# A change to a kernel

A Trainium2 kernel in Tile for eight cores. Each change is traced through the code before it is run; then its result is given, and at the end why.

## The reference

~~~python
import numpy as np
import jax
import jax.numpy as jnp
def _softmax(x, axis=-1):
    return jax.nn.softmax(x, axis=axis)
def _gelu(x):
    return jax.nn.gelu(x, approximate=True)
def _silu(x):
    return jax.nn.silu(x)
def _sigmoid(x):
    return jax.nn.sigmoid(x)
def _layernorm(x, axis=-1, eps=1e-05):
    m = jnp.mean(x, axis=axis, keepdims=True)
    v = jnp.var(x, axis=axis, keepdims=True)
    return (x - m) / jnp.sqrt(v + eps)
def _scatter_add(tgt, idx, src, axis=0):
    return tgt.at[idx].add(src)
def _segment_sum(src, seg, n):
    return jax.ops.segment_sum(src, seg, n)
kernel_name = 'mk_adj_resnorm_d1_adj_r2_649efa'
def setup_float32(seed: int=0):
    np.random.seed(seed)
    _w = jnp.asarray
    def _rec_inputs():
        import jax
        import jax.numpy as jnp
        _gk = jax.random.key(0)
        x = -0.000929 + 1 * jax.random.normal(jax.random.fold_in(_gk, 1), (8192, 128), jnp.float32)
        _w = (1.0 + jnp.arange(8192, dtype=jnp.float32)) ** (-0.5)
        _w = _w / _w.mean()
        _pij = jnp.clip(0.00195312 * _w[:, None] * _w[None, :], 0.0, 1.0)
        _a = jax.random.uniform(jax.random.fold_in(_gk, 2), (8192, 8192)) < _pij
        _af = _a.astype(jnp.float32)
        adj = _af
        return (x, adj)
    x, adj = _rec_inputs()
    def _L0_gnn_setup():
        import jax, jax.numpy as jnp
        import numpy as np
        N, IN_DIM, OUT_DIM, HEADS = (2048, 128, 128, 4)
        D_K = OUT_DIM // HEADS
        NEG_SLOPE = 0.2
        key = jax.random.key(0)
        k1, k2, k3, k4, k5 = jax.random.split(key, 5)
        H = jax.random.normal(k1, (N, IN_DIM), dtype=jnp.float32)
        A = jax.random.randint(k2, (N, N), 0, 2).astype(jnp.float32)
        W = jax.random.normal(k3, (OUT_DIM, IN_DIM), dtype=jnp.float32) * (1.0 / np.sqrt(IN_DIM))
        a_l = jax.random.normal(k4, (HEADS, D_K), dtype=jnp.float32) * 0.1
        a_r = jax.random.normal(k5, (HEADS, D_K), dtype=jnp.float32) * 0.1
        return {'H': H, 'A': A, 'W': W, 'a_l': a_l, 'a_r': a_r}
    _L0_gnn_all = _L0_gnn_setup()
    _L0_gnn_in = {k: v for k, v in _L0_gnn_all.items() if k in ('W', 'a_l', 'a_r')}
    del _L0_gnn_all
    return {'x': x, 'adj': adj, 'L0_gnn_W': _L0_gnn_in['W'], 'L0_gnn_a_l': _L0_gnn_in['a_l'], 'L0_gnn_a_r': _L0_gnn_in['a_r']}
def reference_float32(x, adj, L0_gnn_W, L0_gnn_a_l, L0_gnn_a_r):
    import jax
    import jax.numpy as jnp
    def _L0_gnn_ref(H, A, W, a_l, a_r):
        import jax, jax.numpy as jnp
        import numpy as np
        N, IN_DIM, OUT_DIM, HEADS = (2048, 128, 128, 4)
        D_K = OUT_DIM // HEADS
        NEG_SLOPE = 0.2
        n = H.shape[0]
        A_tilde = A + jnp.eye(n, dtype=A.dtype)
        mask = A_tilde > 0
        Wh = (H @ W.T).reshape(n, HEADS, D_K)
        score_l = jnp.einsum('nhd,hd->nh', Wh, a_l)
        score_r = jnp.einsum('nhd,hd->nh', Wh, a_r)
        e = score_l[:, :, None] + score_r.T[None, :, :]
        e = jnp.where(e >= 0, e, NEG_SLOPE * e)
        e = jnp.where(mask[:, None, :], e, -jnp.inf)
        alpha = jax.nn.softmax(e, axis=2)
        out = jnp.einsum('nhm,mhd->nhd', alpha, Wh).reshape(n, OUT_DIM)
        return jax.nn.elu(out)
    x = _layernorm(x + _L0_gnn_ref(x, adj, L0_gnn_W, L0_gnn_a_l, L0_gnn_a_r), axis=-1)
    return x
_drawn_inputs = setup_float32
def setup_float32(seed=0):
    import zlib
    import numpy as np
    out = dict(_drawn_inputs(seed))
    spreads = {}
    factors = {}
    for name, (base, spread) in spreads.items():
        noise = np.random.default_rng([zlib.crc32(name.encode()), seed]).standard_normal(out[name].shape)
        drawn = base * np.exp(spread * noise) if base else spread * noise
        out[name] = jnp.asarray(drawn.astype(out[name].dtype))
    for name, factor in factors.items():
        out[name] = (out[name] * factor).astype(out[name].dtype)
    return out
def setup_inputs():
    return {k: jnp.asarray(v).astype(jnp.bfloat16) for k, v in setup_float32(0).items()}
def reference(**inputs):
    out = reference_float32(**{k: v.astype(jnp.float32) for k, v in inputs.items()})
    return jax.tree.map(lambda v: v.astype(jnp.bfloat16), out)
~~~

## The kernel

This version passes the check below.

~~~python
from contextlib import ExitStack
import concourse.bass as bass
import concourse.tile as tile
from concourse import mybir
BF = mybir.dt.bfloat16
F32 = mybir.dt.float32
ALU = mybir.AluOpType
AF = mybir.ActivationFunctionType
PSUM = bass.MemoryType.PSUM
N = 8192
ROWS = 1024
NB = 8
H = 4
D = 32
DA = D + 1
BIG = 128.0
C_ROWS = 124
POOL_SHARE = 1.75
CHUNK = 13
KINDS = "DCDCDCDCDCDCD" * 5
NT = len(KINDS)
SHORT = 38
GROUPS = [(13 * q + a, 13 * q + b) for q in range(5) for a, b in ((0, 4), (4, 7), (7, 10), (10, 13))]
BUFS = {"raw": 10, "m": 6, "mc": 5, "pd": 4, "pp": 8, "pc": 10, "xt": 2, "w": 1}
def make_tiles():
    tiles = []
    j = 0
    for t, k in enumerate(KINDS):
        rows = C_ROWS if k == "C" else 128
        if t == SHORT:
            rows = N - sum(C_ROWS if q == "C" else 128 for q in KINDS) + 128
        tiles.append((j, rows))
        j += rows
    assert j == N and 0 < tiles[SHORT][1] <= 128 and KINDS[SHORT] == "D"
    return tiles
class Plan:
    LAT = 0.16
    def __init__(self, bufs, start):
        self.steps = []
        self.free = {k: [(0.0, i) for i in range(n)] for k, n in bufs.items()}
        self.start = start
    def add(self, eng, dur, due, deps, emit, acq=(), rel=(), ready=0.0, out_lat=None):
        s = dict(eng=eng, dur=dur, due=due, deps=[d for d in deps if d is not None], emit=emit,
                 acq=list(acq), rel=list(rel), ready=ready, end=None, lat=self.LAT if out_lat is None else out_lat)
        self.steps.append(s)
        return s
    def run(self):
        uses, held, freed = {}, {}, {}
        for s in self.steps:
            for key in s["rel"]:
                uses[key] = uses.get(key, 0) + 1
        engines = {}
        for i, s in enumerate(self.steps):
            s["n"] = i
            engines.setdefault(s["eng"], []).append(s)
        now = {e: self.start.get(e, 0.0) for e in engines}
        order = []
        left = len(self.steps)
        while left:
            e = min((e for e in engines if engines[e]), key=lambda q: now[q])
            t = now[e]
            best, soon = None, None
            for s in engines[e]:
                r = s["ready"]
                for d in s["deps"]:
                    if d["end"] is None:
                        r = None
                        break
                    r = max(r, d["end"] + (d["lat"] if d["eng"] != e else 0.0))
                if r is None:
                    continue
                for key in s["acq"]:
                    fl = self.free[key[0]]
                    if not fl:
                        r = None
                        break
                    r = max(r, min(fl)[0])
                if r is None:
                    continue
                if r <= t + 1e-9:
                    if best is None or (s["due"], s["n"]) < (best["due"], best["n"]):
                        best = s
                elif soon is None or r < soon:
                    soon = r
            if best is None:
                later = [now[q] for q in engines if q != e and engines[q] and now[q] > t]
                same = [q for q in engines if q != e and engines[q] and now[q] == t]
                nxt = min(later) if later else None
                if soon is not None:
                    nxt = soon if nxt is None else min(nxt, soon)
                if same and (nxt is None or True):
                    nxt = (t + 0.005) if nxt is None else min(nxt, t + 0.005)
                assert nxt is not None, "plan is stuck"
                assert t < 400, "plan is stuck"
                now[e] = max(nxt, t + 0.001)
                continue
            s = best
            for key in s["acq"]:
                fl = self.free[key[0]]
                b = min(fl)
                fl.remove(b)
                held[key] = b[1]
            s["begin"] = t
            s["end"] = now[e] = t + s["dur"]
            for key in s["rel"]:
                uses[key] -= 1
                freed[key] = max(freed.get(key, 0.0), s["end"])
                if uses[key] == 0:
                    self.free[key[0]].append((freed[key] + s["lat"], held[key]))
            engines[e].remove(s)
            order.append(s)
            left -= 1
        order.sort(key=lambda s: (s["begin"], s["n"]))
        self.held = held
        return order
def input_shard_spec():
    return {"adj": (("core_a", "core_b", "hbm"), None)}
def kernel(tc: tile.TileContext, ins: dict, outs: list) -> None:
    nc = tc.nc
    x, adj, W, a_l, a_r = (
        ins["x"], ins["adj"], ins["L0_gnn_W"], ins["L0_gnn_a_l"], ins["L0_gnn_a_r"],
    )
    out = outs[0]
    tiles = make_tiles()
    c_tiles = [t for t in range(NT) if KINDS[t] == "C"]
    c_index = {t: i for i, t in enumerate(c_tiles)}
    ET = mybir.EngineType
    with ExitStack() as es:
        cst = es.enter_context(tc.tile_pool(name="cst", bufs=1))
        psp = es.enter_context(tc.tile_pool(name="psp", bufs=1, space=PSUM))
        es.enter_context(
            tc.manual_schedule(engines={ET.PE, ET.Activation, ET.DVE, ET.Pool, ET.SP})
        )
        pid = nc.sync.partition_id()
        def ctile(shape, dt, name):
            return cst.tile(shape, dt, name=name)
        buf = {
            "raw": [ctile([128, ROWS], BF, f"raw{i}") for i in range(BUFS["raw"])],
            "m": [ctile([128, ROWS], BF, f"m{i}") for i in range(BUFS["m"])],
            "mc": [ctile([128, ROWS], BF, f"mc{i}") for i in range(BUFS["mc"])],
            "pd": [ctile([128, 3, ROWS], BF, f"pd{i}") for i in range(BUFS["pd"])],
            "pp": [ctile([128, ROWS], BF, f"pp{i}") for i in range(BUFS["pp"])],
            "pc": [ctile([128, ROWS], BF, f"pc{i}") for i in range(BUFS["pc"])],
            "xt": [psp.tile([128, ROWS], F32, name=f"xt{i}") for i in range(BUFS["xt"])],
            "w": [psp.tile([128, 512], F32, name=f"w{i}") for i in range(BUFS["w"])],
        }
        acc = [psp.tile([128, 512], F32, name=f"acc{b}") for b in range(3)]
        WT = ctile([128, 128], BF, "WT")
        xoT = ctile([128, ROWS], BF, "xoT")
        xT = ctile([128, N], BF, "xT")
        Wn = ctile([128, 128], BF, "Wn")
        acol = ctile([128, 2], BF, "acol")
        xown = ctile([128, NB, 128], BF, "xown")
        dgb = ctile([128, NB, 128], BF, "dgb")
        def load_x(q):
            nc.sync.dma_start_transpose(
                xT[:, q * 2048 : (q + 1) * 2048].rearrange("p (a f) -> p a f", a=1),
                x[q * 2048 : (q + 1) * 2048, :],
            )
        nc.scalar.dma_start(out=Wn[:], in_=W[:, :])
        nc.scalar.dma_start(out=acol[:, 0:1], in_=a_l[:, :].rearrange("h (d o) -> (h d) o", o=1))
        nc.gpsimd.dma_start(out=acol[:, 1:2], in_=a_r[:, :].rearrange("h (d o) -> (h d) o", o=1))
        nc.scalar.preload_act_table_set("natural_log_exp_and_others")
        load_x(0)
        nc.sync.dma_start_transpose(
            xoT[:].rearrange("p (a f) -> p a f", a=1), x[bass.ds(pid * ROWS, ROWS), :]
        )
        nc.sync.dma_start_transpose(WT[:].rearrange("p (a f) -> p a f", a=1), W[:, :])
        hm = ctile([128, H], F32, "hm")
        nc.vector.memset(hm[:], 0.0)
        for h in range(H):
            nc.vector.memset(hm[h * D : (h + 1) * D, h : h + 1], 1.0)
        epsc = ctile([128, 1], F32, "epsc")
        nc.vector.memset(epsc[:], 1e-5)
        ident = ctile([128, 128], BF, "ident")
        sel = ctile([128, H, 128], BF, "sel")
        nc.gpsimd.memset(sel[:], 0.0)
        nc.gpsimd.affine_select(
            out=sel[:], in_=sel[:], compare_op=ALU.not_equal, fill=1.0,
            base=-C_ROWS, pattern=[[-1, H], [0, 128]], channel_multiplier=1,
        )
        nc.gpsimd.affine_select(
            out=sel[:, :, 0:C_ROWS], in_=sel[:, :, 0:C_ROWS], compare_op=ALU.not_equal, fill=BIG,
            base=0, pattern=[[0, H], [-1, C_ROWS]], channel_multiplier=1,
        )
        nc.gpsimd.memset(ident[:], 0.0)
        nc.gpsimd.affine_select(
            out=ident[:], in_=ident[:], compare_op=ALU.not_equal, fill=1.0,
            base=0, pattern=[[-1, 128]], channel_multiplier=1,
        )
        Aext = ctile([128, 8], BF, "Aext")
        nc.vector.tensor_scalar(out=Aext[:, 0:4], in0=hm[:], scalar1=acol[:, 0:1], scalar2=None, op0=ALU.mult)
        nc.vector.tensor_scalar(out=Aext[:, 4:8], in0=hm[:], scalar1=acol[:, 1:2], scalar2=None, op0=ALU.mult)
        wv = buf["w"][0]
        nc.tensor.matmul(wv[:, 0:8], lhsT=Wn[:], rhs=Aext[:], start=True, stop=True)
        wlr = ctile([128, 8], BF, "wlr")
        nc.vector.tensor_copy(out=wlr[:], in_=wv[:, 0:8])
        wlrep = ctile([128, H, 128], BF, "wlrep")
        nc.vector.tensor_copy(
            out=wlrep[:], in_=wlr[:, 0:4].rearrange("p (h o) -> p h o", o=1).broadcast_to([128, H, 128])
        )
        Grow = ctile([H, ROWS], BF, "Grow")
        Gb = [ctile([128, ROWS], BF, f"Gb{h}") for h in range(H)]
        gp = buf["xt"][0]
        for u in range(2):
            us = slice(u * 512, (u + 1) * 512)
            nc.tensor.matmul(gp[0:H, us], lhsT=wlr[:, 0:4], rhs=xoT[:, us], start=True, stop=True)
        nc.scalar.activation(Grow[:], gp[0:H, :], AF.Exp, scale=0.8)
        def acc_mm(ib, c0, c1, lhsT, rhs):
            b, s = divmod(ib, 3)
            st = not started[b]
            started[b] = True
            nc.tensor.matmul(
                acc[b][:, s * H * DA + c0 : s * H * DA + c1], lhsT=lhsT, rhs=rhs,
                start=st, stop=True, skip_group_check=True,
            )
        started = [False] * 3
        plan = Plan(BUFS, {"SP": 3.8, "PE": 7.0, "ACT": 7.6, "DVE": 4.0, "POOL": 8.0})
        def place(key):
            return buf[key[0]][plan.held[key]]
        def add(*a, **k):
            return plan.add(*a, **k)
        X0, XO, WTT = 5.0, 6.0, 6.8
        c_step, d_step, t0 = 4.05, 3.65, 11.0
        due = {}
        nd = 0
        for t in range(NT):
            if KINDS[t] == "C":
                due[t] = t0 + c_step * c_index[t]
            else:
                due[t] = t0 + d_step * nd
                nd += 1
        raw = {}
        xq = {0: None}
        gfill = []
        for i in range(BUFS["mc"]):
            gfill.append(
                add("SP", 0.25, t0 - 9 + 0.1 * i, [], lambda i=i: nc.sync.dma_start(out=buf["mc"][i][C_ROWS:128, :], in_=Grow[:]),
                    ready=7.5, out_lat=2.0)
            )
        n_x = 1
        def load(t):
            j0 = tiles[t][0]
            nc.sync.dma_start_transpose(
                place(("raw", t))[:].rearrange("p (a f) -> p a f", a=1), adj[:, j0 : j0 + 128]
            )
        for t in range(NT):
            if n_x < 4 and tiles[t][0] + 2000 >= n_x * 2048 and t >= 3 * n_x:
                xq[n_x] = add("SP", 1.8, due[t] - 14.01, [], lambda q=n_x: load_x(q), out_lat=2.0)
                n_x += 1
            raw[t] = add("SP", 0.9, due[t] - 14.0, [], lambda t=t: load(t), acq=[("raw", t)], out_lat=2.0)
        def xdep(t):
            return xq[min(3, (tiles[t][0] + 127) // 2048)]
        g_done = []
        for h in range(H):
            def g_mm(h=h):
                g = place(("xt", f"g{h}"))
                for u in range(2):
                    us = slice(u * 512, (u + 1) * 512)
                    nc.tensor.matmul(g[:, us], lhsT=wlrep[:, h, :], rhs=xoT[:, us], start=True, stop=True)
            def g_act(h=h):
                nc.scalar.activation(Gb[h][:], place(("xt", f"g{h}"))[:], AF.Exp, scale=0.8)
            s = add("PE", 0.86, h * 0.01, [], g_mm, acq=[("xt", f"g{h}")], ready=XO)
            g_done.append(add("ACT", 0.92, h * 0.01, [s], g_act, rel=[("xt", f"g{h}")]))
        TH, NTH, F1, F2 = {}, {}, {}, {}
        V1 = [ctile([128, hi - lo, H, DA], BF, f"V1_{g}") for g, (lo, hi) in enumerate(GROUPS)]
        V2 = [
            ctile([128, len([t for t in range(lo, hi) if KINDS[t] == "C"]), H, DA], BF, f"V2_{g}")
            for g, (lo, hi) in enumerate(GROUPS)
        ]
        group_of = {t: g for g, (lo, hi) in enumerate(GROUPS) for t in range(lo, hi)}
        th_ok, f1_ok, f2_ok, nth_ok = {}, {}, {}, {}
        for c in range(NT // CHUNK):
            lo, hi = c * CHUNK, (c + 1) * CHUNK
            n = CHUNK * H
            for dct, nm in ((TH, "TH"), (NTH, "NTH"), (F1, "F1"), (F2, "F2")):
                dct[c] = ctile([128, n], F32, f"{nm}{c}")
            w = ("w", f"s{c}")
            dl = due[lo] - 8.0 if c else 0.005
            def sc_mm(lo=lo, hi=hi, w=w):
                rp = place(w)
                for t in range(lo, hi):
                    j0 = tiles[t][0]
                    nc.tensor.matmul(
                        rp[:, (t - lo) * H : (t - lo + 1) * H], lhsT=xT[:, j0 : j0 + 128], rhs=wlr[:, 4:8],
                        start=True, stop=True, skip_group_check=True,
                    )
            def sc_act(dst, scale, c=c, n=n, w=w):
                nc.scalar.activation(dst[c][:], place(w)[:, 0:n], AF.Exp, scale=scale)
            s = add("PE", 0.5, dl, [xdep(hi - 1)], sc_mm, acq=[w], ready=X0)
            th_ok[c] = add("ACT", 0.25, dl, [s], lambda f=sc_act: f(TH, -0.8), rel=[w])
            f1_ok[c] = add("ACT", 0.25, dl, [s], lambda f=sc_act: f(F1, 1.0), rel=[w])
            f2_ok[c] = add("ACT", 0.25, dl, [s], lambda f=sc_act: f(F2, 0.2), rel=[w])
            nth_ok[c] = add(
                "DVE", 0.08, dl, [th_ok[c]],
                lambda c=c: nc.vector.tensor_scalar(
                    out=NTH[c][:], in0=TH[c][:], scalar1=-1.0, scalar2=-BIG, op0=ALU.mult, op1=ALU.add
                ),
            )
        def per_tile(dct, t):
            c = t // CHUNK
            return dct[c], (t - c * CHUNK) * H
        v_ok = {}
        for g, (lo, hi) in enumerate(GROUPS):
            n = hi - lo
            c = lo // CHUNK
            w = ("w", f"v{g}")
            cs = [t for t in range(lo, hi) if KINDS[t] == "C"]
            a, b = cs[0] - lo, cs[-1] - lo + 1
            dl = due[lo] - 4.0 if g else 0.02
            def v_mm(lo=lo, hi=hi, w=w):
                vp = place(w)
                for t in range(lo, hi):
                    j0 = tiles[t][0]
                    nc.tensor.matmul(
                        vp[:, (t - lo) * 128 : (t - lo + 1) * 128], lhsT=xT[:, j0 : j0 + 128], rhs=WT[:],
                        start=True, stop=True, skip_group_check=True,
                    )
            def fcol(dct, lo=lo, n=n):
                f, o = per_tile(dct, lo)
                return f[:, o : o + n * H].rearrange("p (t h o) -> p t h o", h=H, o=1)
            def vsrc(w=w, n=n):
                return place(w)[:, 0 : n * 128].rearrange("p (t h d) -> p t h d", h=H, d=D)
            def v_den(g=g, a=a, b=b, fcol=fcol):
                nc.gpsimd.tensor_copy(out=V1[g][:, :, :, D : D + 1], in_=fcol(F1))
                nc.gpsimd.tensor_copy(out=V2[g][:, :, :, D : D + 1], in_=fcol(F2)[:, a:b:2])
            def v1_mul(g=g, n=n, fcol=fcol, vsrc=vsrc):
                nc.vector.tensor_tensor(
                    out=V1[g][:, :, :, 0:D], in0=vsrc(), in1=fcol(F1).broadcast_to([128, n, H, D]), op=ALU.mult
                )
            def v2_mul(g=g, a=a, b=b, k=len(cs), fcol=fcol, vsrc=vsrc):
                nc.vector.tensor_tensor(
                    out=V2[g][:, :, :, 0:D], in0=vsrc()[:, a:b:2],
                    in1=fcol(F2)[:, a:b:2].broadcast_to([128, k, H, D]), op=ALU.mult,
                )
            s = add("PE", 0.06 * n, dl, [xdep(hi - 1)], v_mm, acq=[w], ready=WTT)
            s0 = add("POOL", 0.35, dl, [f1_ok[c], f2_ok[c]], v_den)
            s1 = add("DVE", 0.07 + 0.135 * n, dl, [s, f1_ok[c]], v1_mul, rel=[w])
            s2 = add("DVE", 0.07 + 0.135 * len(cs), dl, [s, f2_ok[c]], v2_mul, rel=[w])
            v_ok[g] = [s0, s1, s2]
        def product(t, src, h):
            rows = tiles[t][1]
            g = group_of[t]
            p, o = src()
            for ib in range(NB):
                sl = slice(ib * 128, (ib + 1) * 128)
                pv = p[0:rows, sl] if o is None else p[0:rows, o, sl]
                acc_mm(ib, h * DA, (h + 1) * DA, pv, V1[g][0:rows, t - GROUPS[g][0], h, :])
        def c_tile(t):
            rows = tiles[t][1]
            g = group_of[t]
            c = t // CHUNK
            mk = ("mc", t)
            def mask():
                nc.vector.tensor_scalar(
                    out=place(mk)[0:rows, :], in0=place(("raw", t))[0:rows, :], scalar1=0.0, scalar2=None,
                    op0=ALU.is_gt,
                )
            def mterm():
                vv = V2[g][0:rows, c_index[t] - c_index[[q for q in range(*GROUPS[g]) if KINDS[q] == "C"][0]]]
                for ib in range(NB):
                    acc_mm(
                        ib, 0, H * DA, place(mk)[0:rows, ib * 128 : (ib + 1) * 128], vv.rearrange("p h d -> p (h d)")
                    )
            m = add("DVE", 0.345, due[t] - 6.0, [raw[t]] + gfill, mask, acq=[mk], rel=[("raw", t)])
            for h in range(H):
                xk, pk = ("xt", f"x{t}.{h}"), ("pc", f"{t}.{h}")
                def xmm(h=h, xk=xk):
                    for u in range(2):
                        us = slice(u * 512, (u + 1) * 512)
                        nc.tensor.matmul(
                            place(xk)[:, us], lhsT=sel[:, h, :], rhs=place(mk)[:, us], start=True, stop=True
                        )
                def xact(h=h, xk=xk, pk=pk):
                    nth, o = per_tile(NTH, t)
                    nc.scalar.activation(
                        place(pk)[0:rows, :], place(xk)[0:rows, :], AF.Relu, bias=nth[0:rows, o + h : o + h + 1]
                    )
                s = add("PE", 0.44, due[t] + h - 6.0, [m], xmm, acq=[xk], rel=[mk])
                s = add("ACT", 1.0, due[t] + h, [s, nth_ok[c]], xact, acq=[pk], rel=[xk])
                add("PE", 0.23, due[t] + h + 2.0, [s] + v_ok[g], lambda h=h, pk=pk: product(t, lambda: (place(pk), None), h),
                    rel=[pk])
            add("PE", 0.46, due[t] + 3.0, [m] + v_ok[g], mterm, rel=[mk])
        n_pool = 0
        def d_tile(t, n):
            nonlocal n_pool
            rows = tiles[t][1]
            g = group_of[t]
            c = t // CHUNK
            mk = ("m", t)
            npool = min(2, max(1, int(round((n + 1) * POOL_SHARE)) - n_pool))
            n_pool += npool
            nv = H - npool
            def mask():
                nc.vector.tensor_scalar(
                    out=place(mk)[0:rows, :], in0=place(("raw", t))[0:rows, :], scalar1=0.0, scalar2=None,
                    op0=ALU.is_gt,
                )
            def grow(dst, h):
                th, o = per_tile(TH, t)
                nc.vector.tensor_scalar(
                    out=dst, in0=Gb[h][0:rows, :], scalar1=th[0:rows, o + h : o + h + 1], scalar2=None, op0=ALU.max
                )
            m = add("DVE", 0.345, due[t] - 1.5, [raw[t]], mask, acq=[mk], rel=[("raw", t)])
            for h in range(npool):
                pk = ("pp", f"{t}.{h}")
                s = add("DVE", 0.4, due[t] - 1.0 + 0.01 * h, [g_done[h], th_ok[c]],
                        lambda h=h, pk=pk: grow(place(pk)[0:rows, :], h), acq=[pk])
                s = add("POOL", 2.09, due[t] + h, [s, m],
                        lambda pk=pk: nc.gpsimd.tensor_tensor(
                            out=place(pk)[0:rows, :], in0=place(pk)[0:rows, :], in1=place(mk)[0:rows, :], op=ALU.mult
                        ), rel=[mk])
                add("PE", 0.23, due[t] + 4.0 + 2 * h, [s] + v_ok[g],
                    lambda h=h, pk=pk: product(t, lambda: (place(pk), None), h), rel=[pk])
            dk = ("pd", t)
            last = []
            for k in range(nv):
                h = npool + k
                last.append(
                    add("DVE", 0.4, due[t] - 0.5 + 0.01 * k, [g_done[h], th_ok[c]],
                        lambda h=h, k=k: grow(place(dk)[0:rows, k, :], h), acq=[dk] if k == 0 else [])
                    if k == 0 else
                    add("DVE", 0.4, due[t] - 0.5 + 0.01 * k, [g_done[h], th_ok[c], last[0]],
                        lambda h=h, k=k: grow(place(dk)[0:rows, k, :], h))
                )
            def mul():
                nc.vector.tensor_tensor(
                    out=place(dk)[0:rows, 0:nv, :], in0=place(dk)[0:rows, 0:nv, :],
                    in1=place(mk)[0:rows].rearrange("p (a f) -> p a f", a=1).broadcast_to([rows, nv, ROWS]),
                    op=ALU.mult,
                )
            s = add("DVE", 0.06 + 0.54 * nv, due[t] - 0.4, last + [m], mul, rel=[mk])
            for k in range(nv):
                h = npool + k
                add("PE", 0.23, due[t] + 3.0 + 0.1 * k, [s] + v_ok[g],
                    lambda h=h, k=k: product(t, lambda: (place(dk), k), h), rel=[dk])
        nd = 0
        for t in range(NT):
            if KINDS[t] == "C":
                c_tile(t)
            else:
                d_tile(t, nd)
                nd += 1
        dgm = ctile([128, NB, 128], BF, "dgm")
        dcol = ctile([128, NB], F32, "dcol")
        dlt = ctile([128, NB], F32, "dlt")
        dpos = ctile([128, NB], F32, "dpos")
        dG = ctile([128, NB, H], F32, "dG")
        dT = ctile([128, NB, H], F32, "dT")
        dF = ctile([128, NB, H], F32, "dF")
        dv = ctile([128, NB, H, DA], BF, "dv")
        DD = 60.0
        def own_loads():
            nc.sync.dma_start(
                out=xown[:], in_=x[bass.ds(pid * ROWS, ROWS), :].rearrange("(b p) f -> p b f", p=128)
            )
            for ib in range(NB):
                nc.sync.dma_start(
                    out=dgb[:, ib, :],
                    in_=adj[ib * 128 : (ib + 1) * 128, bass.ds(pid * ROWS + ib * 128, 128)],
                )
        def diag_delta():
            nc.vector.tensor_tensor(
                out=dgm[:], in0=dgb[:],
                in1=ident[:].rearrange("p (a f) -> p a f", a=1).broadcast_to([128, NB, 128]), op=ALU.mult,
            )
            nc.vector.tensor_reduce(out=dcol[:], in_=dgm[:], op=ALU.add, axis=mybir.AxisListType.X)
            nc.vector.tensor_scalar(out=dlt[:], in0=dcol[:], scalar1=-1.0, scalar2=None, op0=ALU.is_gt)
            nc.vector.tensor_scalar(out=dpos[:], in0=dcol[:], scalar1=0.0, scalar2=None, op0=ALU.is_gt)
            nc.vector.tensor_tensor(out=dlt[:], in0=dlt[:], in1=dpos[:], op=ALU.subtract)
        def own_scores():
            lrp = place(("w", "own"))
            for ib in range(NB):
                nc.tensor.matmul(
                    lrp[:, ib * 8 : ib * 8 + 8], lhsT=xoT[:, ib * 128 : (ib + 1) * 128], rhs=wlr[:],
                    start=True, stop=True, skip_group_check=True,
                )
        def own_exp():
            lr = place(("w", "own"))[:, 0:64].rearrange("p (b c) -> p b c", c=8)
            nc.scalar.activation(dG[:], lr[:, :, 0:4], AF.Exp, scale=0.8)
            nc.scalar.activation(dT[:], lr[:, :, 4:8], AF.Exp, scale=-0.8)
            nc.scalar.activation(dF[:], lr[:, :, 4:8], AF.Exp)
        def own_weight():
            nc.vector.tensor_tensor(out=dG[:], in0=dG[:], in1=dT[:], op=ALU.max)
            nc.vector.tensor_tensor(out=dG[:], in0=dG[:], in1=dF[:], op=ALU.mult)
            nc.vector.tensor_tensor(
                out=dG[:], in0=dG[:],
                in1=dlt[:].rearrange("p (b o) -> p b o", o=1).broadcast_to([128, NB, H]), op=ALU.mult,
            )
            nc.vector.tensor_copy(
                out=dv[:, :, :, D : D + 1], in_=dG[:].rearrange("p b (h o) -> p b h o", o=1)
            )
        def own_wh(q):
            for k in range(4):
                ib = q * 4 + k
                nc.tensor.matmul(
                    place(("w", f"own{q}"))[:, k * 128 : (k + 1) * 128], lhsT=xoT[:, ib * 128 : (ib + 1) * 128],
                    rhs=WT[:], start=True, stop=True, skip_group_check=True,
                )
        def own_dv(q):
            nc.vector.tensor_tensor(
                out=dv[:, q * 4 : q * 4 + 4, :, 0:D],
                in0=place(("w", f"own{q}"))[:].rearrange("p (b h d) -> p b h d", b=4, h=H),
                in1=dG[:, q * 4 : q * 4 + 4, :].rearrange("p b (h o) -> p b h o", o=1).broadcast_to([128, 4, H, D]),
                op=ALU.mult,
            )
        def own_add():
            for ib in range(NB):
                acc_mm(ib, 0, H * DA, ident[:], dv[:, ib].rearrange("p h d -> p (h d)"))
        s = add("SP", 1.2, DD - 25, [], own_loads, ready=DD - 25, out_lat=2.5)
        s_d = add("DVE", 2.1, DD - 8, [s], diag_delta)
        s = add("PE", 0.3, DD - 8, [], own_scores, acq=[("w", "own")], ready=DD - 14)
        s = add("ACT", 0.75, DD - 7, [s], own_exp, rel=[("w", "own")])
        s_w = add("DVE", 0.35, DD - 3, [s, s_d], own_weight)
        own = []
        for q in range(2):
            s = add("PE", 0.24, DD + 3 * q, [s_w], lambda q=q: own_wh(q), acq=[("w", f"own{q}")])
            own.append(add("DVE", 0.61, DD + 3 * q, [s], lambda q=q: own_dv(q), rel=[("w", f"own{q}")]))
        add("PE", 0.46, DD + 6, own, own_add)
        order = plan.run()
        for s in order:
            s["emit"]()
        fin = es.enter_context(tc.tile_pool(name="fin", bufs=1))
        o = fin.tile([128, NB, H, D], F32, name="o")
        rec = fin.tile([128, NB, H], F32, name="rec")
        for b in range(3):
            nb = min(3, NB - b * 3)
            av = acc[b][:, 0 : nb * H * DA].rearrange("p (s h d) -> p s h d", s=nb, h=H)
            nc.vector.reciprocal(
                out=rec[:, b * 3 : b * 3 + nb, :], in_=av[:, :, :, D : D + 1].rearrange("p s h o -> p s (h o)")
            )
            nc.vector.tensor_tensor(
                out=o[:, b * 3 : b * 3 + nb], in0=av[:, :, :, 0:D],
                in1=rec[:, b * 3 : b * 3 + nb, :].rearrange("p s (h o) -> p s h o", o=1).broadcast_to([128, nb, H, D]),
                op=ALU.mult,
            )
        of = o[:].rearrange("p b h d -> p (b h d)")
        mn = fin.tile([128, NB * 128], F32, name="mn")
        ex = fin.tile([128, NB * 128], F32, name="ex")
        yy = fin.tile([128, NB, 128], F32, name="yy")
        yf = yy[:].rearrange("p b f -> p (b f)")
        nc.vector.tensor_scalar(out=mn[:], in0=of, scalar1=0.0, scalar2=None, op0=ALU.min)
        nc.scalar.activation(ex[:], mn[:], AF.Exp)
        nc.vector.scalar_tensor_tensor(
            out=yf, in0=of, scalar=0.0, in1=xown[:].rearrange("p b f -> p (b f)"), op0=ALU.max, op1=ALU.add
        )
        nc.vector.tensor_tensor(out=yf, in0=yf, in1=ex[:], op=ALU.add)
        st = fin.tile([128, NB, 6], F32, name="st")
        mv = fin.tile([128, NB, 2], F32, name="mv")
        for ib in range(NB):
            nc.vector.bn_stats(out=st[:, ib, :], in_=yy[:, ib, :])
            nc.vector.bn_aggr(out=mv[:, ib, :], in_=st[:, ib, :])
        rstd = fin.tile([128, NB], F32, name="rstd")
        nc.scalar.activation(
            rstd[:], mv[:, :, 1:2].rearrange("p b o -> p (b o)"), AF.Ln, bias=epsc[:, 0:1]
        )
        nc.scalar.activation(rstd[:], rstd[:], AF.Exp, scale=-0.5)
        res = fin.tile([128, NB, 128], BF, name="res")
        for ib in range(NB):
            nc.vector.tensor_scalar(
                out=res[:, ib, :], in0=yy[:, ib, :], scalar1=mv[:, ib, 0:1], scalar2=rstd[:, ib : ib + 1],
                op0=ALU.subtract, op1=ALU.mult,
            )
        every = fin.tile([128, 8, NB * 128], BF, name="every")
        with tc.collective(replica_groups=[list(range(8))], shared_outs=[every[:]], sems=1) as cc:
            (recv,) = cc.sems
            inc = cc.remote_dma_broadcast_einops(
                every[:], res[:].rearrange("p b f -> p (b f)"), remote_sem=recv, repeat="R p f -> S p R f"
            )
            cc.wait_inc(recv, 16, acquire=[every[:]])
        ov = out[:, :].rearrange("(r b p) f -> p r b f", r=8, p=128)
        for r in range(8):
            eng = nc.sync if r % 2 == 0 else nc.scalar
            eng.dma_start(out=ov[:, r], in_=every[:, r, :].rearrange("p (b f) -> p b f", f=128))
~~~

## The check

Each version is built for the chip and then run in the instruction-level simulator with its race detector on. The run must end, and the outputs must be finite and agree with the reference within bounds. A version can fail by a data race, a semaphore race, a deadlock, NaN or inf, wrong values, a read of memory that it has not written, or a refusal by the build. The simulator fills memory that was never written with NaN and refuses most reads of bytes that still belong to an earlier tile. Tile gives a tile its slot at its first write; tiles of one tag take their slots in the order in which the code first writes them, while other ready work may be reordered; a deadlock over slots is found when the kernel is built. The race detector takes semaphore waits and drains, with what follows from them, as order. Queue order serves between TensorE's matmuls and transposes, except in the row-tile case below; on another engine it does not order a compute instruction's write after an earlier compute instruction's read, whatever the distance. It also counts as data races, when nothing orders them, two engines on one PSUM bank and 32-partition quadrant, reads included; two matmuls from different row tiles of one tiling mode into one bank and quadrant; and two Pool instructions in which different Q7 cores both read or both write the same 16 partitions, the cores being counted from each operand's start partition. A wait on an engine's compute instruction covers its earlier compute instructions. Most reads of SBUF or PSUM bytes last written under another tensor's name are refused, padding included.

## Change 1, to the kernel above

~~~diff
--- before.py
+++ after.py
@@ -2,6 +2,7 @@
 import concourse.bass as bass
 import concourse.tile as tile
 from concourse import mybir
+from concourse.libnrt import PhysicalAddress, get_dma_mask_from_physical, logical_to_physical_core_id
 BF = mybir.dt.bfloat16
 F32 = mybir.dt.float32
 ALU = mybir.AluOpType
@@ -15,11 +16,10 @@
 DA = D + 1
 BIG = 128.0
 C_ROWS = 124
-POOL_SHARE = 1.75
+POOL_SHARE = 1.85
 CHUNK = 13
-KINDS = "DCDCDCDCDCDCD" * 5
+KINDS = "DC" * 32 + "D"
 NT = len(KINDS)
-SHORT = 38
 GROUPS = [(13 * q + a, 13 * q + b) for q in range(5) for a, b in ((0, 4), (4, 7), (7, 10), (10, 13))]
 BUFS = {"raw": 10, "m": 6, "mc": 5, "pd": 4, "pp": 8, "pc": 10, "xt": 2, "w": 1}
 def make_tiles():
@@ -27,11 +27,9 @@
     j = 0
     for t, k in enumerate(KINDS):
         rows = C_ROWS if k == "C" else 128
-        if t == SHORT:
-            rows = N - sum(C_ROWS if q == "C" else 128 for q in KINDS) + 128
         tiles.append((j, rows))
         j += rows
-    assert j == N and 0 < tiles[SHORT][1] <= 128 and KINDS[SHORT] == "D"
+    assert j == N
     return tiles
 class Plan:
     LAT = 0.16
@@ -151,7 +149,6 @@
         Wn = ctile([128, 128], BF, "Wn")
         acol = ctile([128, 2], BF, "acol")
         xown = ctile([128, NB, 128], BF, "xown")
-        dgb = ctile([128, NB, 128], BF, "dgb")
         def load_x(q):
             nc.sync.dma_start_transpose(
                 xT[:, q * 2048 : (q + 1) * 2048].rearrange("p (a f) -> p a f", a=1),
@@ -262,18 +259,18 @@
                 nc.scalar.activation(Gb[h][:], place(("xt", f"g{h}"))[:], AF.Exp, scale=0.8)
             s = add("PE", 0.86, h * 0.01, [], g_mm, acq=[("xt", f"g{h}")], ready=XO)
             g_done.append(add("ACT", 0.92, h * 0.01, [s], g_act, rel=[("xt", f"g{h}")]))
-        TH, NTH, F1, F2 = {}, {}, {}, {}
+        TH, NTH, F1 = {}, {}, {}
         V1 = [ctile([128, hi - lo, H, DA], BF, f"V1_{g}") for g, (lo, hi) in enumerate(GROUPS)]
         V2 = [
             ctile([128, len([t for t in range(lo, hi) if KINDS[t] == "C"]), H, DA], BF, f"V2_{g}")
             for g, (lo, hi) in enumerate(GROUPS)
         ]
         group_of = {t: g for g, (lo, hi) in enumerate(GROUPS) for t in range(lo, hi)}
-        th_ok, f1_ok, f2_ok, nth_ok = {}, {}, {}, {}
+        th_ok, f1_ok, nth_ok = {}, {}, {}
         for c in range(NT // CHUNK):
             lo, hi = c * CHUNK, (c + 1) * CHUNK
             n = CHUNK * H
-            for dct, nm in ((TH, "TH"), (NTH, "NTH"), (F1, "F1"), (F2, "F2")):
+            for dct, nm in ((TH, "TH"), (NTH, "NTH"), (F1, "F1")):
                 dct[c] = ctile([128, n], F32, f"{nm}{c}")
             w = ("w", f"s{c}")
             dl = due[lo] - 8.0 if c else 0.005
@@ -290,7 +287,6 @@
             s = add("PE", 0.5, dl, [xdep(hi - 1)], sc_mm, acq=[w], ready=X0)
             th_ok[c] = add("ACT", 0.25, dl, [s], lambda f=sc_act: f(TH, -0.8), rel=[w])
             f1_ok[c] = add("ACT", 0.25, dl, [s], lambda f=sc_act: f(F1, 1.0), rel=[w])
-            f2_ok[c] = add("ACT", 0.25, dl, [s], lambda f=sc_act: f(F2, 0.2), rel=[w])
             nth_ok[c] = add(
                 "DVE", 0.08, dl, [th_ok[c]],
                 lambda c=c: nc.vector.tensor_scalar(
@@ -323,20 +319,19 @@
                 return place(w)[:, 0 : n * 128].rearrange("p (t h d) -> p t h d", h=H, d=D)
             def v_den(g=g, a=a, b=b, fcol=fcol):
                 nc.gpsimd.tensor_copy(out=V1[g][:, :, :, D : D + 1], in_=fcol(F1))
-                nc.gpsimd.tensor_copy(out=V2[g][:, :, :, D : D + 1], in_=fcol(F2)[:, a:b:2])
             def v1_mul(g=g, n=n, fcol=fcol, vsrc=vsrc):
                 nc.vector.tensor_tensor(
                     out=V1[g][:, :, :, 0:D], in0=vsrc(), in1=fcol(F1).broadcast_to([128, n, H, D]), op=ALU.mult
                 )
-            def v2_mul(g=g, a=a, b=b, k=len(cs), fcol=fcol, vsrc=vsrc):
+            def v2_mul(g=g, a=a, b=b, k=len(cs), fcol=fcol):
                 nc.vector.tensor_tensor(
-                    out=V2[g][:, :, :, 0:D], in0=vsrc()[:, a:b:2],
-                    in1=fcol(F2)[:, a:b:2].broadcast_to([128, k, H, D]), op=ALU.mult,
+                    out=V2[g][:], in0=V1[g][:, a:b:2], in1=fcol(TH)[:, a:b:2].broadcast_to([128, k, H, DA]),
+                    op=ALU.mult,
                 )
             s = add("PE", 0.06 * n, dl, [xdep(hi - 1)], v_mm, acq=[w], ready=WTT)
-            s0 = add("POOL", 0.35, dl, [f1_ok[c], f2_ok[c]], v_den)
+            s0 = add("POOL", 0.15, dl, [f1_ok[c]], v_den)
             s1 = add("DVE", 0.07 + 0.135 * n, dl, [s, f1_ok[c]], v1_mul, rel=[w])
-            s2 = add("DVE", 0.07 + 0.135 * len(cs), dl, [s, f2_ok[c]], v2_mul, rel=[w])
+            s2 = add("DVE", 0.07 + 0.135 * len(cs), dl + 0.3, [s0, s1, th_ok[c]], v2_mul)
             v_ok[g] = [s0, s1, s2]
         def product(t, src, h):
             rows = tiles[t][1]
@@ -441,8 +436,7 @@
             else:
                 d_tile(t, nd)
                 nd += 1
-        dgm = ctile([128, NB, 128], BF, "dgm")
-        dcol = ctile([128, NB], F32, "dcol")
+        dcol = ctile([128, NB], BF, "dcol")
         dlt = ctile([128, NB], F32, "dlt")
         dpos = ctile([128, NB], F32, "dpos")
         dG = ctile([128, NB, H], F32, "dG")
@@ -454,17 +448,13 @@
             nc.sync.dma_start(
                 out=xown[:], in_=x[bass.ds(pid * ROWS, ROWS), :].rearrange("(b p) f -> p b f", p=128)
             )
+            flat = adj[:, :].flatten()
             for ib in range(NB):
                 nc.sync.dma_start(
-                    out=dgb[:, ib, :],
-                    in_=adj[ib * 128 : (ib + 1) * 128, bass.ds(pid * ROWS + ib * 128, 128)],
+                    out=dcol[:, ib : ib + 1],
+                    in_=flat[bass.ds(pid * ROWS + ib * 128 * (N + 1), 128, N + 1)].rearrange("(p o) -> p o", o=1),
                 )
         def diag_delta():
-            nc.vector.tensor_tensor(
-                out=dgm[:], in0=dgb[:],
-                in1=ident[:].rearrange("p (a f) -> p a f", a=1).broadcast_to([128, NB, 128]), op=ALU.mult,
-            )
-            nc.vector.tensor_reduce(out=dcol[:], in_=dgm[:], op=ALU.add, axis=mybir.AxisListType.X)
             nc.vector.tensor_scalar(out=dlt[:], in0=dcol[:], scalar1=-1.0, scalar2=None, op0=ALU.is_gt)
             nc.vector.tensor_scalar(out=dpos[:], in0=dcol[:], scalar1=0.0, scalar2=None, op0=ALU.is_gt)
             nc.vector.tensor_tensor(out=dlt[:], in0=dlt[:], in1=dpos[:], op=ALU.subtract)
@@ -508,7 +498,7 @@
             for ib in range(NB):
                 acc_mm(ib, 0, H * DA, ident[:], dv[:, ib].rearrange("p h d -> p (h d)"))
         s = add("SP", 1.2, DD - 25, [], own_loads, ready=DD - 25, out_lat=2.5)
-        s_d = add("DVE", 2.1, DD - 8, [s], diag_delta)
+        s_d = add("DVE", 0.3, DD - 8, [s], diag_delta)
         s = add("PE", 0.3, DD - 8, [], own_scores, acq=[("w", "own")], ready=DD - 14)
         s = add("ACT", 0.75, DD - 7, [s], own_exp, rel=[("w", "own")])
         s_w = add("DVE", 0.35, DD - 3, [s, s_d], own_weight)
@@ -521,54 +511,69 @@
         for s in order:
             s["emit"]()
         fin = es.enter_context(tc.tile_pool(name="fin", bufs=1))
-        o = fin.tile([128, NB, H, D], F32, name="o")
-        rec = fin.tile([128, NB, H], F32, name="rec")
+        drp = es.enter_context(tc.tile_pool(name="drp", bufs=1, space=bass.MemoryType.DRAM))
+        gath = [drp.tile([8, nb, 128, 128], BF, name=f"gath{b}") for b, nb in enumerate((3, 3, 2))]
+        res = [fin.tile([128, nb, 128], BF, name=f"res{b}") for b, nb in enumerate((3, 3, 2))]
         for b in range(3):
             nb = min(3, NB - b * 3)
             av = acc[b][:, 0 : nb * H * DA].rearrange("p (s h d) -> p s h d", s=nb, h=H)
-            nc.vector.reciprocal(
-                out=rec[:, b * 3 : b * 3 + nb, :], in_=av[:, :, :, D : D + 1].rearrange("p s h o -> p s (h o)")
-            )
+            o = fin.tile([128, nb, H, D], F32, name=f"o{b}")
+            rec = fin.tile([128, nb, H], F32, name=f"rec{b}")
+            ex = fin.tile([128, nb * 128], F32, name=f"ex{b}")
+            yy = fin.tile([128, nb, 128], F32, name=f"yy{b}")
+            yf = yy[:].rearrange("p b f -> p (b f)")
+            of = o[:].rearrange("p b h d -> p (b h d)")
+            st = fin.tile([128, nb, 6], F32, name=f"st{b}")
+            mv = fin.tile([128, nb, 2], F32, name=f"mv{b}")
+            rstd = fin.tile([128, nb], F32, name=f"rstd{b}")
+            nbias = fin.tile([128, nb], F32, name=f"nbias{b}")
+            nc.vector.reciprocal(out=rec[:], in_=av[:, :, :, D : D + 1].rearrange("p s h o -> p s (h o)"))
             nc.vector.tensor_tensor(
-                out=o[:, b * 3 : b * 3 + nb], in0=av[:, :, :, 0:D],
-                in1=rec[:, b * 3 : b * 3 + nb, :].rearrange("p s (h o) -> p s h o", o=1).broadcast_to([128, nb, H, D]),
-                op=ALU.mult,
-            )
-        of = o[:].rearrange("p b h d -> p (b h d)")
-        mn = fin.tile([128, NB * 128], F32, name="mn")
-        ex = fin.tile([128, NB * 128], F32, name="ex")
-        yy = fin.tile([128, NB, 128], F32, name="yy")
-        yf = yy[:].rearrange("p b f -> p (b f)")
-        nc.vector.tensor_scalar(out=mn[:], in0=of, scalar1=0.0, scalar2=None, op0=ALU.min)
-        nc.scalar.activation(ex[:], mn[:], AF.Exp)
-        nc.vector.scalar_tensor_tensor(
-            out=yf, in0=of, scalar=0.0, in1=xown[:].rearrange("p b f -> p (b f)"), op0=ALU.max, op1=ALU.add
-        )
-        nc.vector.tensor_tensor(out=yf, in0=yf, in1=ex[:], op=ALU.add)
-        st = fin.tile([128, NB, 6], F32, name="st")
-        mv = fin.tile([128, NB, 2], F32, name="mv")
-        for ib in range(NB):
-            nc.vector.bn_stats(out=st[:, ib, :], in_=yy[:, ib, :])
-            nc.vector.bn_aggr(out=mv[:, ib, :], in_=st[:, ib, :])
-        rstd = fin.tile([128, NB], F32, name="rstd")
-        nc.scalar.activation(
-            rstd[:], mv[:, :, 1:2].rearrange("p b o -> p (b o)"), AF.Ln, bias=epsc[:, 0:1]
-        )
-        nc.scalar.activation(rstd[:], rstd[:], AF.Exp, scale=-0.5)
-        res = fin.tile([128, NB, 128], BF, name="res")
-        for ib in range(NB):
-            nc.vector.tensor_scalar(
-                out=res[:, ib, :], in0=yy[:, ib, :], scalar1=mv[:, ib, 0:1], scalar2=rstd[:, ib : ib + 1],
-                op0=ALU.subtract, op1=ALU.mult,
-            )
-        every = fin.tile([128, 8, NB * 128], BF, name="every")
-        with tc.collective(replica_groups=[list(range(8))], shared_outs=[every[:]], sems=1) as cc:
-            (recv,) = cc.sems
-            inc = cc.remote_dma_broadcast_einops(
-                every[:], res[:].rearrange("p b f -> p (b f)"), remote_sem=recv, repeat="R p f -> S p R f"
-            )
-            cc.wait_inc(recv, 16, acquire=[every[:]])
-        ov = out[:, :].rearrange("(r b p) f -> p r b f", r=8, p=128)
-        for r in range(8):
-            eng = nc.sync if r % 2 == 0 else nc.scalar
-            eng.dma_start(out=ov[:, r], in_=every[:, r, :].rearrange("p (b f) -> p b f", f=128))
+                out=o[:], in0=av[:, :, :, 0:D],
+                in1=rec[:].rearrange("p s (h o) -> p s h o", o=1).broadcast_to([128, nb, H, D]), op=ALU.mult,
+            )
+            nc.scalar.activation(ex[:], of, AF.Exp)
+            nc.vector.scalar_tensor_tensor(
+                out=yf, in0=of, scalar=0.0, in1=xown[:, b * 3 : b * 3 + nb].rearrange("p b f -> p (b f)"),
+                op0=ALU.max, op1=ALU.add,
+            )
+            nc.vector.scalar_tensor_tensor(out=yf, in0=ex[:], scalar=1.0, in1=yf, op0=ALU.min, op1=ALU.add)
+            for k in range(nb):
+                nc.vector.bn_stats(out=st[:, k, :], in_=yy[:, k, :])
+            for k in range(nb):
+                nc.vector.bn_aggr(out=mv[:, k, :], in_=st[:, k, :])
+            nc.scalar.activation(
+                rstd[:], mv[:, :, 1:2].rearrange("p b o -> p (b o)"), AF.Ln, bias=epsc[:, 0:1]
+            )
+            nc.scalar.activation(rstd[:], rstd[:], AF.Exp, scale=-0.5)
+            nc.vector.scalar_tensor_tensor(
+                out=nbias[:], in0=mv[:, :, 0:1].rearrange("p b o -> p (b o)"), scalar=-1.0, in1=rstd[:],
+                op0=ALU.mult, op1=ALU.mult,
+            )
+            for k in range(nb):
+                nc.scalar.activation(
+                    res[b][:, k, :], yy[:, k, :], AF.Identity, bias=nbias[:, k : k + 1], scale=rstd[:, k : k + 1]
+                )
+        ov = out[:, :].rearrange("(r b p) f -> r b (p f)", r=8, p=128)
+        with tc.collective(replica_groups=[list(range(8))], shared_outs=[g[:] for g in gath], sems=3) as cc:
+            for arm in tc.SwitchCoreId([ET.Pool, ET.SP], n=256):
+                me = arm.logical % 8
+                root = logical_to_physical_core_id(arm.logical - me, arm.node_id_4, trn_type="TRN2")
+                pa = PhysicalAddress.from_phys(root)
+                mask = get_dma_mask_from_physical(arm.pa.phys, root)
+                total = 0
+                for r in range(8):
+                    peer = logical_to_physical_core_id(arm.logical - me + r, arm.node_id_4, trn_type="TRN2")
+                    total += bin(get_dma_mask_from_physical(peer, root)).count("1")
+                for b in range(3):
+                    cc.remote_dma(
+                        gath[b][me].rearrange("s p f -> p s f"), res[b][:], remote_sem=cc.sems[b],
+                        pid=pa.pnc, routing_id=pa.rid, dma_engine_mask=mask,
+                    )
+                if me == 0:
+                    for b in range(3):
+                        cc.wait_inc(cc.sems[b], total, acquire=[gath[b][:]])
+                        nb = min(3, NB - 3 * b)
+                        nc.sync.dma_start(
+                            out=ov[:, 3 * b : 3 * b + nb], in_=gath[b][:].rearrange("r b p f -> r b (p f)")
+                        )
~~~

### Trace

1. Hunks, in order.
 - Imports of physical-id helpers.
 - `POOL_SHARE` 1.85; `KINDS = "DC" * 32 + "D"`; `SHORT` and its assert removed.
 - `dgb`, `F2`, `f2_ok` removed.
 - `v_den` loses its V2 copy; `v2_mul` becomes V1 × TH, no longer reading PSUM slot `w`.
 - `dgm` removed; `dcol` becomes bf16 [128, 8], filled by eight strided DMAs.
 - `diag_delta` shortened, its plan duration 0.3.
 - Tail split per accumulator bank b = 0, 1, 2, with new tiles `o{b}`, `ex{b}`, `yy{b}`, `nbias{b}`, `res{b}`.
 - The SBUF broadcast into `every` becomes a gather into DRAM tiles `gath{b}` on one core, using three semaphores.

2. Tiling. 33 D tiles give 4224 columns and 32 C tiles give 3968; the sum is 8192, so `assert j == N` holds. NT = 65 = 5 × 13. Tile 64 starts at 8064, so `adj[:, j0 : j0 + 128]` ends at 8192 exactly. The last C tile, 63, starts at 31·252 + 128 = 7940 and reads to 8068, which is in bounds. Every D tile now has 128 rows and every C tile 124. Each `mc` slot has rows 0..123 from `mask` and rows 124..127 from `gfill`, so the 128-row `xmm` reads nothing unwritten.

3. Groups. C is now every odd t, while GROUPS starts at 13q. Group (0,4): C = 1, 3, so a=1, b=4, and `a:b:2` picks two. Group (13,17): C = 13, 15, a=0, b=3, two. Group (20,23): C = 21 only, a=1, b=2, one. Group (62,65): C = 63, one. V2's width counts the same tiles. `mterm` subtracts the first C index of the group, so it stays in range. C is every odd t, so the step of 2 holds across the chunk seams too.

4. Pool share. At n=0, round(1.85)=2; n=1, 4−2=2; n=2, 6−4=2; n=3, 7−6=1. `nv` is 2 or 3 and `pd` has 3 planes. Closed.

5. Order of x quarters. `xq[1]` is added at t=3, `xq[2]` at t=17 (j=2144 ≥ 2096), `xq[3]` at t=33 (j=4160 ≥ 4144). All exist before `xdep` is called. On SP they carry no slot and rising due times, so they are emitted in order.

6. Can the planner stick on the only `w` slot? If `v_mm` for group 8 (tiles 26..28) takes `w` before `sc_mm` of chunk 2, then `v1_mul` waits on `f1_ok[2]`, which waits on `w`. Group 8 needs `xq[1]` (tile 28 starts at 3528), while chunk 2 needs `xq[2]` (tile 38 starts at 4788), so the order is not forced by dependences. The due times are 50.45 for the scores and 54.45 for the group. `xq[2]` has due 43.4 − 14.01 = 29.39. SP would issue it after about 17 tile loads, at about 22 in plan time, ready near 26. Before group 8, slot `w` must pass through s0, v0..v3, s1 and v4..v7; each pass waits for a DVE multiply whose due time competes with masks and products. Reaching group 8 by 26 is improbable but not excluded by hand. The changed release, by `v1_mul` alone, frees `w` only slightly sooner. A residual risk.

7. V2 value. TH = exp(−0.8 r), and V1 holds Wh·exp(r) with exp(r) in column D. The product is Wh·exp(0.2 r) with exp(0.2 r) in column D, matching the former F2. The extra bf16 rounding of V1 is small. Shapes are all [128, k, 4, 33]; the broadcast TH view ends in a size-1 dim. `[s0, s1, th_ok[c]]` emits both V1 writers and TH before this read, and `v_ok[g]` includes s2 for the consumers. All operands are in SBUF from partition 0, so the VectorE quadrant hazard in the Trainium skill's "VectorE: DVE Perf Modes" does not arise.

8. Slot counts. `w` for v{g} is released by s1 only, and `v2_mul` no longer calls `vsrc`. For s{c} it is released by TH and F1, its only readers. Consistent.

9. Diagonal. The shard has 1024 rows of 8192. Local row i has its diagonal at i·8192 + pid·1024 + i = pid·1024 + i·8193. With i = ib·128 + p this is the printed start plus p·8193. At pid=7, ib=7, p=127: 7168 + 896·8193 + 127·8193 = 8388607, the last element of 8388608. No access out of bounds. Whether the slice helper would bound start + 128·8193 instead is not printed. Each DMA writes one bf16 column of `dcol`; the eight writes name different bytes.

10. `dlt` = (dcol > −1) − (dcol > 0) = 1 − mask, from bf16 input to fp32. Plan dependence s covers `own_loads`. `ident` is still written and used by `own_add`; nothing else reads `dgb` or `dgm`.

11. Tail mathematics. `yy` = max(o,0) + x + min(exp(o),1), which is elu + 1 + x; the constant vanishes under the layer norm. o is a weighted mean of Wh, so exp(o) cannot reach inf. `res` = Identity(rstd·yy − mean·rstd). For b=2, nb=2: `xown[:, 6:8]` and `acc[2]` columns 0..263, all written. PSUM reads are VectorE only, one PSUM input each, after the accumulating matmuls that Tile orders. The ScalarE page lists identity as filler in every table set. SBUF shrinks, since `every` alone was 16 KiB.

12. Gather addressing. `gath[b][me]` rearranged is [128, nb, 128], equal to `res[b]`. Core me writes only index me, so senders touch disjoint bytes. Output view `(r b p) f -> r b (p f)` maps r·1024 + b·128 + p, matching `gath` [r, b, p, f]; slices 0:3, 3:6 and 6:8 cover all blocks.

13. Semaphores. Sender r uses `get_dma_mask_from_physical(arm.pa.phys, root)`; the root adds the popcounts of the same function for r=0..7. Each semaphore b receives one set from every sender and is waited on for the whole sum, so no partial count suffices; the DMA page's point that only the full count means landed is kept. The former wait of 16 for eight senders fits two each. The three blocks use distinct semaphores, so no increment of one can satisfy another.

14. Does the root alone waiting leave a hang or race? Other cores never wait on their `sems`, and nothing sends to them. `acquire=[gath[b][:]]` precedes the `nc.sync.dma_start` that reads it. The peers' readiness for writing sits inside `tc.collective`, whose lines are not printed.

15. Only me == 0 writes `out`, where previously each core wrote all of it. Whether outputs of other cores are compared is not printed; one complete output exists, on core 0. A residual risk.

16. Weighing. No certain fault was met. The riskiest new access is the root's read of `gath`, closed by `cc.wait_inc(cc.sems[b], total, acquire=[gath[b][:]])`. The remaining doubts are the unwritten outputs on cores 1..7, the builder's handling of the strided dynamic slice, and the planner's `w` order. The forecast is a pass.

Verdict before the run: it passes the check (chance of passing: 70 in 100).

### Result

The version passed the check.

## Why change 1 passed

A near version produced NaN or inf:

~~~text
concourse.bass_interp.WorkerFailure: Worker process crashed during simulation: 3 (exit code 1), 4 (exit code 1), 5 (exit code 1), 6 (exit code 1), 7 (exit code 1), 8 (exit code 1)
Worker 3 raised bass_rust.NonfiniteError: gath0_3616 has 393216 nan elements, 100%
(The other workers' errors are in this exception's `raised`, and on stderr.)
~~~

From that version to this one:

~~~diff
--- before.py
+++ after.py
@@ -555,6 +555,7 @@
                     res[b][:, k, :], yy[:, k, :], AF.Identity, bias=nbias[:, k : k + 1], scale=rstd[:, k : k + 1]
                 )
+        ov = out[:, :].rearrange("(r b p) f -> r b (p f)", r=8, p=128)
         with tc.collective(replica_groups=[list(range(8))], shared_outs=[g[:] for g in gath], sems=3) as cc:
-            for arm in tc.SwitchCoreId([ET.Pool], n=256):
+            for arm in tc.SwitchCoreId([ET.Pool, ET.SP], n=256):
                 me = arm.logical % 8
                 root = logical_to_physical_core_id(arm.logical - me, arm.node_id_4, trn_type="TRN2")
@@ -573,7 +574,6 @@
                     for b in range(3):
                         cc.wait_inc(cc.sems[b], total, acquire=[gath[b][:]])
-        ov = out[:, :].rearrange("(r b p) f -> r b (p f)", r=8, p=128)
-        for b, nb in enumerate((3, 3, 2)):
-            nc.sync.dma_start(
-                out=ov[:, 3 * b : 3 * b + nb], in_=gath[b][:].rearrange("r b p f -> r b (p f)")
-            )
+                        nb = min(3, NB - 3 * b)
+                        nc.sync.dma_start(
+                            out=ov[:, 3 * b : 3 * b + nb], in_=gath[b][:].rearrange("r b p f -> r b (p f)")
+                        )
~~~

The easiest place to break is the read of `gath`. Each core allocates `gath[b]`, but every `cc.remote_dma` targets `root`, so only the core with `me == 0` receives data. The change keeps `nc.sync.dma_start(` for `ov` under `if me == 0:`, after `cc.wait_inc(cc.sems[b], total, acquire=[gath[b][:]])`. `ET.SP` is in `tc.SwitchCoreId` because that arm now issues on SP.

The deciding rule is a settled tool fact: `cc.wait_inc` executes nothing by default. It makes this core's later accesses of the acquired buffer wait for the count. In the passing version the dependent read sits inside the root's arm and waits for that arm's `total`.

The near version switched only `ET.Pool` and issued the three output DMAs after the join, on every core. There the join pads the other arms up to the largest count, so the wait is satisfied without data arriving. On a core that is not the root, `gath0` was still the simulator's NaN filling. The message fits: 8·3·128·128 = 393216 elements, 100% NaN. The DMA into `ov` is the only instruction in the printed code that reads `gath0`; the message does not name it, nor say which core worker 3 ran.

The check ran both versions in the simulator, not on a chip.

The trace in hindsight. The forecast was right. Step 16 named the `gath` read and its `acquire`, which covers the root. Step 14 saw that nothing is sent to the other cores and step 15 that they do not write `out`, but neither saw that keeping the read off them is what prevents NaN. Step 14's "Other cores never wait on their `sems`" is too strong: the join pads their counts up to the root's, and the end of the kernel waits for every announced count, which needs no data on those cores.

Step 6 is false in "group 8 (tiles 26..28)": `GROUPS[8]` is (26, 30), tiles 26 to 29, and its last tile starts at 3656. The quarter is still `xq[1]`, as 3783 // 2048 = 1. Its "after about 17 tile loads" is an estimate that leaves out the ten `raw` slots. Its "each pass waits for a DVE multiply" is false for s0 and s1, whose slot is released by the two ACT exponentials, TH and F1.

The result settles the planner's `w` order, the strided slice and the unwritten outputs: none failed the check. Step 13's mask counts and step 14's peer readiness rested on unprinted code.

To carry over. When a broadcast to every core becomes a gather to one root, check that each read of the gathered buffer runs only on the core that receives, inside the arm that declares its count.
